# A change to a kernel

A Trainium2 kernel in raw Bass. Each change is traced through the code before it is run; then its result is given, and at the end why.

## The inputs

From the reference program:

~~~python
kernel_name = 'mk_gnn_preln_d4_gnn_r8_87c4cf'
~~~

The reference program's inputs, by name, type and shape:

~~~text
x: float32 [6250, 128]
src: int32 [206250]
dst: int32 [206250]
edge_attr_128: float32 [206250, 128]
edge_attr_2: float32 [206250, 2]
edge_weight: float32 [206250]
L1_gnn_mW1: float32 [258, 128]
L1_gnn_mb1: float32 [128]
L1_gnn_mW2: float32 [128, 128]
L1_gnn_mb2: float32 [128]
L1_gnn_uW1: float32 [256, 128]
L1_gnn_ub1: float32 [128]
L1_gnn_uW2: float32 [128, 128]
L1_gnn_ub2: float32 [128]
L1_gnn_gamma: float32 [128]
L1_gnn_beta: float32 [128]
L2_gnn_weight: float32 [128, 128]
L2_gnn_bias: float32 [128]
L3_gnn_W1: float32 [3, 128, 128]
L3_gnn_b1: float32 [3, 128]
L3_gnn_g1: float32 [3, 128]
L3_gnn_be1: float32 [3, 128]
L3_gnn_W2: float32 [3, 128, 128]
L3_gnn_b2: float32 [3, 128]
L3_gnn_g2: float32 [3, 128]
L3_gnn_be2: float32 [3, 128]
~~~

## The kernel

This version passes the check below. Parts that the changes do not touch are left out, as marked.

~~~python
from contextlib import ExitStack
import concourse.bass as bass
from concourse import mybir
FP32 = mybir.dt.float32
I32 = mybir.dt.int32
ALU = mybir.AluOpType
ACT = mybir.ActivationFunctionType
ENG = mybir.EngineType
NODES = 6250
EDGES = 206250
F = 128
P = 128
BLOCKS = -(-NODES // P)
LAST = NODES - (BLOCKS - 1) * P
TILES = -(-EDGES // P)
TG = -(-TILES // P)
EROWS = TG * P * P
BSTEPS = 35
STEPS = 1712
ESTEPS = BLOCKS * BSTEPS
SG = -(-STEPS // P)
TROWS = SG * P
# ... lines 23 to 37 left out
WN = 2
WCOLS = WN * BLOCKS
WPB = P // WN
WINDOWS = BLOCKS * WPB
WG = -(-WINDOWS // P)
# ... lines 43 to 46 left out
GROUPS = WPB // QW
HW = 8
HOTS = WPB // HW
# ... lines 50 to 52 left out
NP = BLOCKS * P
HALF = P // WN
RUN = HALF + 1
SUP = 2 * P
SUPS = EROWS // SUP
WCH = 5
WGC = WG // WCH
# ... lines 60 to 114 left out
assert WCH * WGC == WG and BODIES * U == STEPS and CHUNKS * CHUNK + 1 == BLOCKS and CHUNKS % 2 == 0 and EROWS >= EDGES + BSTEPS * P
assert TROWS >= max(ESTEPS, TILES + BLOCKS - 1) and STEPS % U == 0 and STEPS >= TILES + BLOCKS - 1
def build_gnn(nc, x, rec, dst_rows, ends, sup_ends, attr128, attr2, mW1, mb1, mW2, mb2, uW1, ub1, uW2, ub2, gamma, beta,
              W2g, bias2g, L3W1T, L3b1, L3g1, L3be1, L3W2T, L3b2, L3g2, L3be2, out):
    ctx = ExitStack()
    with ctx:
# ... lines 121 to 124 left out
        flag_tab = nc.dram_tensor("flag_tab", (1, 1), I32).ap()
        weight_mat = nc.dram_tensor("weight_mat", (BLOCKS, P, NP), FP32).ap()
        count_mat = nc.dram_tensor("count_mat", (BLOCKS, P, NP), BF16).ap()
        step_tab = nc.dram_tensor("step_tab", (2, AHEAD + TROWS), I32).ap()
        body_tab = nc.dram_tensor("body_tab", (2, BODIES + 1, 32), I32).ap()
# ... lines 130 to 138 left out
        BIG = sb("BIG", [P, 2 * NP])
# ... lines 140 to 157 left out
        BODY = sb("BODY", [P, 2, 32], I32)
# ... lines 159 to 162 left out
        IDX = sb("IDX", [P, 3, U], I32)
        QUAD_IDX = IDX[:, 0, :].rearrange("p (q u) -> p q u", u=QUAD)
        ACCB = ACC[:, :, 0:PARTS * F // 2].bitcast(BF16)
        STEP_IDX = D_[:, EQ * QUAD * P:EQ * QUAD * P + 3 * BSTEPS].bitcast(I32).rearrange("p (k s) -> p k s", s=BSTEPS)
# ... lines 167 to 172 left out
        TD = ACCf[:, 0:WG * SUP]
        RB = ACCf[:, 0:WG * WN * RUN * 3].rearrange("p (g j c r) -> p g j c r", j=WN, c=RUN, r=3)
        TJ = BIG[:, 0:WGC * SUPS].rearrange("p (k c) -> p k c", c=SUPS)
        DLBI = BIG[:, WGC * SUPS:(WGC + 1) * SUPS].bitcast(I32)
        DLB = BIG[:, (WGC + 1) * SUPS:(WGC + 2) * SUPS]
        LOF = BIG[:, 0:WG * P].rearrange("p (g j c) -> p g j c", j=WN, c=HALF)
        CODEF = BIG[:, WG * P:2 * WG * P].rearrange("p (g j c) -> p g j c", j=WN, c=HALF)
        WF = T1f[:, NP - WG * P:NP].rearrange("p (g j c) -> p g j c", j=WN, c=HALF)
        HOT = (1 + PARTS) * HW * WPAD // 2
        OH1_, at = of_big(NP, HOT)
        WST_, at = of_big(at, 2 * (2 + PARTS) * WPB * 2)
# ... lines 184 to 189 left out
        WST = WST_.bitcast(BF16).rearrange("p (a k w j) -> p a k w j", a=2, k=2 + PARTS, w=WPB)
        RELH0 = WG * WN * RUN * 3
        RELH = ACCf[:, RELH0:RELH0 + TROWS // 2].bitcast(BF16).rearrange("p (g c) -> p g c", c=P)
        AT = T1f[:, NP - SG * 2 * P:NP]
        ATv = AT.rearrange("p (g e c) -> p g e c", e=P, c=2)
        PT = BIG[:, 2 * NP - SG * PARTS * P:2 * NP].bitcast(BF16).rearrange("p (g k e) -> p g k e", k=2 * PARTS, e=P)
# ... lines 196 to 202 left out
        NODE = sb("NODE", [P, 12, F])
# ... lines 204 to 224 left out
        iotai = T1[:, 1, :].bitcast(I32)
# ... lines 226 to 248 left out
        w2i = early(WG, I32)
        wnode = early(WN * WG).rearrange("p (j g) -> p j g", g=WG)
        tw = early(WG)
        twi = early(WG, I32)
        wstart = early(WN * WG, I32).rearrange("p (j g) -> p j g", g=WG)
        held = early(WN * WG).rearrange("p (j g) -> p j g", g=WG)
        over = early(WG)
        flag = sb("flag", [1, 1], I32)
        WS = early(2 * WPB).rearrange("p (k w) -> p k w", w=WPB)
# ... lines 258 to 263 left out
        dlasti = early(TG, I32)
        dlast = early(TG)
        svec = sb("svec", [P, SG])
        sveci = early(SG, I32)
        bs = early(SG)
        dyn = early(2 * SG).rearrange("p (k g) -> p k g", k=2)
        ev = early(BLOCKS)
        eb = early(BLOCKS + 1)
        de = early(BLOCKS)
        own_row = early(2)
        b128 = early(SG)
        ts = early(SG)
        es = early(SG)
        bsi = early(SG, I32)
        esi = early(SG, I32)
        es2i = early(SG, I32)
# ... lines 280 to 285 left out
        RS = BIG[:, 2 * NP - SG * 3 * P:2 * NP].rearrange("p (g c r) -> p g c r", c=P, r=3)
        RELF = BIG[:, 0:SG * P].rearrange("p (g c) -> p g c", c=P)
        SRCF = BIG[:, SG * P:2 * SG * P].rearrange("p (g c) -> p g c", c=P)
        cmp = T2[:, 2 * SG * P:2 * SG * P + SG * (BLOCKS - 1)].rearrange("p (g b) -> p g b", b=BLOCKS - 1)
        assert 2 * SG * P + SG * (BLOCKS - 1) <= NP
# ... lines 291 to 298 left out
        rows_gathered, rel_ready = sem("step_rows_gathered"), sem("rel_rows_ready")
# ... lines 300 to 329 left out
        tw_ready, wstart_ready = sem("window_tile_ready"), sem("window_start_ready")
        chunk_in = [sem(f"window_chunk_then_gathered_rows_in{k}") for k in range(WCH)]
        wcode_ready, wturned, wcopied = sem("window_rows_ready"), sem("window_rows_turned"), sem("window_table_copied")
        td_counted = sem("window_tiles_counted")
# ... lines 334 to 355 left out
        (edges_ready, EDGES_READY), (edges_ps, EDGES_PS) = (cmp_ready, TG + 1), (tau_ready, 2)
# ... lines 357 to 363 left out
        gathered, GATHERED0 = chunk_in[0:QUADS], 16 * WGC * (WN + 1)
# ... lines 365 to 390 left out
        def wait_alone(eng, signal, value):
            eng.wait_ge(signal, value)
            eng.sem_inc(waits_passed, 1)
# ... lines 394 to 397 left out
        def registers(engine, row, i, top, lag=0, n=U):
            _, values = nc.values_load_multi_w_load_instructions(
                row[bass.ds(i, 1), AHEAD - lag:AHEAD - lag + n], engines=[engine], min_val=0, max_val=top,
                skip_runtime_bounds_check_because="computed on the chip, at most the last block or tile")
            return values
        def blk(array, c, nb):
            return array[:, bass.ds(c * CHUNK, nb), :]
        def cols(array, c, nb):
            return array[:, bass.ds(c * CHUNK * P, nb * P)]
# ... lines 407 to 468 left out
        def flag_of(engine, eng):
            eng.wait_ge(flag_out, 16)
            return nc.values_load(flag_tab[0:1, 0:1], engines=[engine], min_val=0, max_val=P * (WN * WG + BLOCKS))
# ... lines 472 to 482 left out
        def _(sp):
# ... lines 484 to 567 left out
            def attr_rows(i, q, first):
                sp.wait_ge(slots_free, i * U + (q + 1) * QUAD)
                for u in range(q * QUAD, (q + 1) * QUAD):
                    sp.dma_start(HE[:, u, F:2 * F], attr128[bass.ds(first[u], P), :]).then_inc(attr_in[q], 16)
            def attr_part(n, first):
# ... lines 573 to 575 left out
                sp.dma_start(HE[:, q * QUAD:q * QUAD + SIZES[r], F:2 * F],
                             attr128[bass.ds(first + r * QUAD * P, SIZES[r] * P), :].rearrange("(u p) f -> p u f", p=P)).then_inc(attr_in[q], 16)
# ... lines 578 to 614 left out
                        first = nc.values_load(BODYf[b:b + 1, 0:1], engines=[ENG.SP], min_val=0, max_val=EDGES,
                                               skip_runtime_bounds_check_because="computed on the chip, at most the number of edges where blocks have fixed steps")
                    if n < QN:
                        attr_part(n, first)
                    for k in WINDOW_LOADS.get(n, ()):
                        edge_window(k)
                    due(n, "x_row", x_row)
                    if n == 2 * QB:
                        sp.wait_ge(q_sb, C1 + 1)
                        layer_loads(0)
                sp.wait_ge(quad_summed, QN)
                for w in range(FW_FIRST + 1):
                    final_window(w)
                sp.wait_ge(group_summed, GROUPS0 + len(GROUPS_OF))
                final_window(FW_FIRST + 1)
                sp.wait_ge(node_free, ALL_NODE_USES)
                sp.wait_ge(xr_used, BLOCKS)
                final_window(FW_FIRST + 2)
                sp.dma_start(CIN[0], count_mat[0, :, :]).then_inc(cblk_in[0], 16)
                for w in range(FW_FIRST + 3, FWINS):
                    sp.wait_ge(fin_ps, FIN0 + 2 * FW_BEFORE[w] + 2)
                    final_window(w)
            def general_loads():
                with sp.Fori(0, BODIES) as i:
                    first = registers(ENG.SP, start_row, i, EROWS - P)
                    for q in range(0, QUADS, 2):
                        attr_rows(i, q, first)
                general_table(T1, sup_sb, C1 + 1)
                sp.wait_ge(s_ready, 4 * C1)
                layer_loads(0)
            two_ways(sp, overfull, edge_loads, general_loads)
            def general_tables():
                sp.wait_ge(layer_in, 128)
                layer_loads(1)
                layer_loads(2)
                general_table(H, h_ready, 4 * C1)
                for l in range(1, LAYERS):
                    general_table(H, gelu_done, l * BLOCKS)
            two_ways(sp, overfull, load_counts, general_tables)
            edges = (0, 16, 32, 44, BLOCKS - 1)
            for lo, hi in zip(edges, edges[1:]):
                sp.wait_ge(out_ready, hi)
                sp.dma_start(out[lo * P:hi * P, :].rearrange("(b p) f -> p b f", p=P), X[:, lo:hi, :]).then_inc(out_stored, 16)
            sp.wait_ge(out_ready, BLOCKS)
            sp.dma_start(out[(BLOCKS - 1) * P:NODES, :], X[0:LAST, BLOCKS - 1, :]).then_inc(out_stored, 16)
            sp.wait_ge(out_stored, 16 * len(edges))
        @block.gpsimd
        def _(pool):
            pool.iota(iotai[:, :], pattern=[[1, P]], base=0, channel_multiplier=0).then_inc(consts, 1)
            pool.memset(ones[:, :], 1.0).then_inc(consts, 1)
            pool.iota(sveci[:, :], pattern=[[P, SG]], base=0, channel_multiplier=1).then_inc(consts, 1)
            pool.memset(ident[:, :], 0.0).then_inc(ident_zero, 1)
            pool.wait_ge(ident_zero, 1)
            pool.affine_select(out=ident[:, :], in_=ident[:, :], compare_op=ALU.not_equal, fill=1.0, base=0,
                               pattern=[[-1, P]], channel_multiplier=1).then_inc(consts, 1)
            pool.memset(epsc[:, :], EPS).then_inc(consts, 1)
            pool.memset(SRC[:, TROWS:TROWS + U], 0).then_inc(consts, 1)
            pool.iota(w2i[:, :], pattern=[[WN * P, WG]], base=0, channel_multiplier=WN).then_inc(consts, 1)
            def chunk_of(j):
                return range(j * WGC, (j + 1) * WGC)
            for j in range(WCH):
                pool.wait_ge(tw_ready, j + 1)
# ... lines 677 to 682 stand in the diff
                                        bass.IndirectOffsetOnAxis(ap=esi[:, g:g + 1], axis=0)).then_inc(rows_gathered, 16)
# ... lines 684 to 696 stand in the diff
            def staged_block(b, par, i):
                at = bass.ds(b * WPB, WPB)
                over4 = lambda flat: flat.rearrange("p (w a) -> p w a", a=1).broadcast_to([P, WPB, 4])
                first = lambda k: WST[:, par, k, :, 0]
                wait_alone(pool, hot_ready, (b + 1) * HOTS)
                pool.tensor_copy(WST[:, par, 0, :, :], over4(LO[:, at]))
                pool.tensor_copy(WST[:, par, 1, :, :], over4(CODE[:, at]))
                pool.tensor_copy(WST[:, par, 2, :, :], over4(WW[:, at])).then_inc(part_staged, 1)
                wait_alone(pool, part_staged, b * 5 + 1)
                pool.tensor_tensor(WS[:, 0, :], WW[:, at], first(2), ALU.subtract).then_inc(part_staged, 1)
                wait_alone(pool, part_staged, b * 5 + 2)
                pool.tensor_copy(WST[:, par, 3, :, :], over4(WS[:, 0, :])).then_inc(part_staged, 1)
                wait_alone(pool, part_staged, b * 5 + 3)
                pool.tensor_tensor(WS[:, 1, :], WS[:, 0, :], first(3), ALU.subtract).then_inc(part_staged, 1)
                wait_alone(pool, part_staged, b * 5 + 4)
                pool.tensor_copy(WST[:, par, 4, :, :], over4(WS[:, 1, :])).then_inc(part_staged, 1)
                wait_alone(pool, part_staged, b * 5 + 5)
                pool.sem_inc(ws_ready, 1)
            def staged_blocks():
                block_pairs(pool, staged_block)
                pool.wait_ge(wsum_ps, BLOCKS + 2)
                pool.wait_ge(mat_out[0], 32 * 25)
                pool.wait_ge(mat_out[1], 32 * 24)
            def stage(col, q, staged):
                pool.tensor_copy(QUAD_IDX[:, q, :], SRC[:, bass.ds(col, QUAD)]).then_inc(staged, 1)
            def gathers(table, at, staged, slots, done):
                stage(0, 0, staged)
                with pool.Fori(0, BODIES) as i:
                    for q in range(QUADS):
                        stage(i * U + (q + 1) * QUAD, (q + 1) % QUADS, staged)
                        pool.wait_ge(staged, at * STAGED + (i * 4 + q + 1))
                        wait_alone(pool, slots, at * STEPS + (i * U + (q + 1) * QUAD))
                        for u in range(q * QUAD, (q + 1) * QUAD):
                            pool.indirect_dma_start(G[:, u % SLOTS, :], None, table,
                                                    bass.IndirectOffsetOnAxis(ap=QUAD_IDX[:, q, u % QUAD:u % QUAD + 1], axis=0)
                                                    ).then_inc(done[u % SLOTS], 16)
                wait_alone(pool, staged, (at + 1) * STAGED)
            def general(at):
                wait_alone(pool, general_out, (at + 1) * 32)
                gathers(tables[0], at, general_staged, general_slots, general_gathered)
            overfull = flag_of(ENG.Pool, pool)
            two_ways(pool, overfull, staged_blocks, lambda: general(0))
            def quad_gathers(i, q):
                wait_alone(pool, staged, i * QUADS + (q + 1))
                for u in range(QUAD):
                    pool.indirect_dma_start(G[:, q * QUAD + u, :], None, tables[1],
                                            bass.IndirectOffsetOnAxis(ap=QUAD_IDX[:, q, u:u + 1], axis=0)).then_inc(gathered[q], 16)
            def edge_gathers():
                for n in range(QN):
                    b, r, q = n // QB, n % QB, n % EQ
                    if r == 0:
                        pool.wait_ge(staged, b + 1)
                    if n >= EQ:
                        pool.wait_ge(rows_added, n - EQ + 1)
                    for u in range(SIZES[r]):
                        pool.indirect_dma_start(G[:, q * QUAD + u, :], None, tables[1],
                                                bass.IndirectOffsetOnAxis(ap=STEP_IDX[:, b % 3, r * QUAD + u:r * QUAD + u + 1], axis=0)).then_inc(gathered[q], 16)
            pool.sem_inc(acc_ready, 1)
            pool.wait_ge(table_out, TABLE_PIECES * 16)
            pool.sem_inc(idx_free, 1)
            def general_edges():
                pool.memset(ACC[:, :, :], 0.0).then_inc(general_init, 1)
# ... lines 759 to 764 left out
            def mean_hidden(c, nb):
                own = slice(c * CHUNK, c * CHUNK + nb)
                pool.tensor_tensor(ACC[:, own, 0:F], ACC[:, own, 0:F], rcnt[:, own].rearrange("p (b a) -> p b a", a=1).broadcast_to([P, nb, F]),
                                   ALU.mult).then_inc(s_ready, 1)
# ... lines 769 to 786 left out
            def next_parts():
# ... lines 788 to 793 left out
                for l in range(LAYERS - 1):
                    to = HP[(l + 1) % 2]
                    with pool.Fori(0, BLOCKS) as v:
# ... lines 797 to 800 left out
                        pool.tensor_tensor(REST, H[:, v, :], to[:, v, 0, :], ALU.subtract).then_inc(rest_step, 1)
# ... lines 802 to 804 left out
                        pool.tensor_tensor(to[:, v, 2, :], REST, to[:, v, 1, :], ALU.subtract).then_inc(parts_ready, 1)
# ... lines 806 to 813 left out
        def _(act):
            for s in copied:
                if s not in (q_sb, agg_sb, o_sb, sup_sb):
                    act.sem_inc(s, 1)
# ... lines 818 to 820 left out
            def relu_norm(n):
                act.wait_ge(norm_ready, n)
                def body(c, nb, par):
                    for j in range(nb):
                        b = c * CHUNK + j
                        last = act.activation(H[:, b, :], X[:, b, :], ACT.Relu, bias=nmr[:, bass.ds(b, 1)], scale=rstd[:, bass.ds(b, 1)])
# ... lines 827 to 838 left out
            for k in range(3 * SG):
                act.wait_ge(turned, k + 1)
                act.activation((SRC, REL, WT)[k % 3][:, k // 3 * P:(k // 3 + 1) * P], PS[k % 4][:, 0:P], ACT.Copy).then_inc(turn_copied, 1)
            act.activation(RELH, RELF, ACT.Copy).then_inc(relh_ready, 1)
            act.wait_ge(at_gathered, 16 * SG)
# ... lines 844 to 859 left out
            act.sem_inc(group_out, BANKS)
            act.sem_inc(count_out, BANKS)
            act.sem_inc(wsum_used, 2)
            def group_copies(b, par, i):
                act.wait_ge(mat_out[par], i * 32)
                act.wait_ge(wsum_ps, b + 1)
                for q in range(GROUPS):
                    act.wait_ge(group_ps, b * GROUPS + q + 1 + RING)
                    for k, to, done in ((0, CB[par], count_out), (1, WB[par], group_out)):
                        of = group_banks(q).rearrange("p (w z) -> p w z", z=WSLOT)[:, :, k * WCOLS:(k + 1) * WCOLS]
                        act.activation(
                            to.rearrange("p (h d) -> p h d", d=P)[:, :, q * QW * WN:(q + 1) * QW * WN].rearrange("p h (w j) -> p h w j", j=WN),
                            of.rearrange("p w (h j) -> p h w j", j=WN), ACT.Copy).then_inc(done, 1)
# ... lines 873 to 878 left out
            two_ways(act, overfull, copied_blocks, lambda: act.sem_inc(waits_passed, 1))
# ... lines 880 to 893 left out
            def stage(col, q):
                act.activation(QUAD_IDX[:, q, :], SRC[:, bass.ds(col, QUAD)], ACT.Copy).then_inc(staged, 1)
            def stage_block(b):
                act.activation(STEP_IDX[:, b % 3, :], SRC[:, b * BSTEPS:(b + 1) * BSTEPS], ACT.Copy).then_inc(staged, 1)
            def load_quad(step, q):
                act.dma_start(RELB[:, q, :], rel_tab[:, bass.ds(step * P, QUAD * P)].broadcast_to([P, QUAD * P])).then_inc(relb_in[q], 16)
                act.dma_start(A18[0:KA, q, :].rearrange("k (u e) -> k u e", e=P),
                              at_tab[bass.ds(step, QUAD), :, :].rearrange("u k e -> k u e")).then_inc(a18_in[q], 16)
            def attr_rows(i, q):
                first = registers(ENG.Activation, start_row, i, EROWS - P, -q * QUAD, QUAD)
                act.wait_ge(slots_free, i * U + (q + 1) * QUAD)
                for u in range(QUAD):
                    act.dma_start(HE[:, q * QUAD + u, F:2 * F], attr128[bass.ds(first[u], P), :]).then_inc(attr_in[q], 16)
# ... lines 907 to 1092 left out
        def _(pe):
# ... lines 1094 to 1098 left out
            pe.wait_ge(edges_ready, EDGES_READY)
            pe.matmul(PS[6][:, 0:BLOCKS], ones[:, :], ev[:, :], start=True, stop=True).then_inc(edges_ps, 1)
            for k in range(3 * SG):
                pe.wait_ge(rel_ready, k // 3 * 2 + min(k % 3 + 1, 2))
                if k >= 4:
                    pe.wait_ge(turn_copied, k - 3)
                of = (SRCF[:, k // 3, :], RELF[:, k // 3, :], RS[:, k // 3, :, 2])[k % 3]
                pe.transpose(PS[k % 4][:, 0:P], of, ident[:, :]).then_inc(turned, 1)
            for k in range(WCOPIES):
                pe.wait_ge(wcode_ready, min(k // 3 * 4 + 3, WG - 1) // WGC + 1)
                pe.wait_ge(turn_copied, 3 * SG)
# ... lines 1110 to 1116 left out
            pe.matmul(PS[7][0:1, 0:1], ones[:, 0:1], over[:, 0:1], start=True, stop=True).then_inc(over_ps, 1)
            pe.wait_ge(flag_out, 16)
            pe.wait_ge(wcopied, WCOPIES)
            pe.sem_inc(group_ps, RING)
# ... lines 1121 to 1171 left out
            def times(ready, offset, ps, sb_, arrayT, weights, pair, base=0, bias=None):
                def body(c, nb, par):
                    pe.wait_ge(ready, c + offset)
                    pe.wait_ge(sb_, base + c)
                    for j in range(nb):
# ... lines 1177 to 1179 left out
                        mm = pe.matmul(to, arrayT[:, bass.ds((c * CHUNK + j) * P, P)], weights, start=bias is None, stop=True)
# ... lines 1181 to 1183 left out
            pe.sem_inc(wsum_ps, 2)
# ... lines 1185 to 1192 left out
            def pq(c, nb, par):
# ... lines 1194 to 1196 left out
                for j in range(nb):
                    lhs = HT[:, bass.ds((c * CHUNK + j) * P, P)]
# ... lines 1199 to 1243 left out
            def times_w2(c, nb):
                pe.wait_ge(sT_sb, c + 2)
                pe.wait_ge(agg_sb, c + 1)
                for j in range(nb):
                    mm = pe.matmul(PS[2][:, j * P:(j + 1) * P], T2[:, bass.ds((c * CHUNK + j) * P, P)], mW2s[:, :], start=True, stop=True)
# ... lines 1249 to 1261 left out
            def times_u2(c, nb):
                pe.wait_ge(u_sb, c + 2)
                pe.wait_ge(o_sb, c + 1)
                for j in range(nb):
                    mm = pe.matmul(PS[5][:, j * P:(j + 1) * P], T2[:, bass.ds((c * CHUNK + j) * P, P)], uW2s[:, :], start=True, stop=True)
# ... lines 1267 to 1273 left out
            def times_wg(c, nb):
                pe.wait_ge(hT_sb, HT_SB["new", c])
                pe.wait_ge(sup_sb, c + 1)
                for j in range(nb):
                    mm = pe.matmul(PS[7][:, j * P:(j + 1) * P], HT[:, bass.ds((c * CHUNK + j) * P, P)], Wgs[:, :], start=True, stop=True)
# ... lines 1279 to 1504 left out
                    node_products(l, BLOCKS - 1)
                for b in range(BLOCKS, BLOCKS + 4):
                    node_products(LAYERS - 1, b)
            def general_layers():
                pe.wait_ge(layer_in, LAYERS * 128)
                for l in range(LAYERS):
                    step_sums(l + 2)
                    staggered(pe, tuple((lag, lambda v, par, _, body=body: body(v, par)) for lag, body in stages(l)))
            two_ways(pe, overfull, dense_layers, general_layers)
        @block.vector
        def _(dve):
            links = [0]
            def link(ins):
                ins.then_inc(link_done, 1)
                links[0] += 1
                dve.wait_ge(link_done, links[0])
            for s in (q_sb, agg_sb, o_sb, sup_sb):
                dve.sem_inc(s, 1)
            def per_block(body):
                with dve.Fori(0, BLOCKS // 7) as i:
                    for j in range(7):
                        body(i * 7 + j)
            def statistics(array, n, wait=None, base=None):
                if wait is None:
                    per_block(lambda b: dve.bn_stats(ST[:, b, :], array[:, b, :]).then_inc(stats_done, 1))
                wait_alone(dve, stats_done, n * BLOCKS)
                steps = (lambda: dve.tensor_tensor(MV[:, :, 0], ST[:, :, 1], ST[:, :, 4], ALU.add),
                         lambda: dve.tensor_tensor(MV[:, :, 1], ST[:, :, 1], ST[:, :, 4], ALU.subtract),
                         lambda: dve.tensor_tensor(ST[:, :, 2], ST[:, :, 2], ST[:, :, 5], ALU.add),
                         lambda: dve.scalar_tensor_tensor(MV[:, :, 1], MV[:, :, 1], 0.25, MV[:, :, 1], ALU.mult, ALU.mult),
                         lambda: dve.tensor_scalar(MV[:, :, 0], MV[:, :, 0], 0.5, None, ALU.mult),
                         lambda: dve.scalar_tensor_tensor(MV[:, :, 1], ST[:, :, 2], 1.0 / F, MV[:, :, 1], ALU.mult, ALU.add))
                for k, step in enumerate(steps):
                    step().then_inc(aggr_done, 1)
                    dve.wait_ge(aggr_done, ((n - 1) * len(steps) if base is None else base) + (k + 1))
            def rstds(n, std):
                dve.wait_ge(std_ready, std)
                dve.reciprocal(rstd[:, :], rstd[:, :]).then_inc(part_done, 1)
                dve.wait_ge(part_done, n)
                dve.scalar_tensor_tensor(nmr[:, :], MV[:, :, 0], -1.0, rstd[:, :], ALU.mult, ALU.mult).then_inc(norm_ready, 1)
            dve.memset(wc[:, :], 0.0).then_inc(a18_clear, 1)
            link(dve.memset(X[:, BLOCKS - 1, :], 0.0))
            dve.sem_inc(acc_ready, 1)
            dve.wait_ge(consts, 7)
            link(dve.tensor_copy(iota[:, :], iotai[:, :]))
            link(dve.tensor_copy(iotab[:, :], iotai[:, :]))
            link(dve.tensor_copy(svec[:, :], sveci[:, :]))
            link(dve.tensor_copy(wnode[:, 0, :], w2i[:, :]))
            dve.tensor_scalar(wnode[:, 1, :], wnode[:, 0, :], 1.0, None, ALU.add)
            dve.tensor_scalar(iotab1[:, :], iota[:, :], 1.0, None, ALU.add)
            dve.tensor_scalar(thrb[:, :], iota[:, 0:BLOCKS - 1], 1.0, float(P), ALU.add, ALU.mult)
            def chunk(array, k):
                return array[:, k * WGC:(k + 1) * WGC]
            dve.wait_ge(dlb_in, 16)
            link(dve.tensor_copy(DLB, DLBI))
            for k in range(WCH):
                for n in range(WGC):
                    g = k * WGC + n
                    last = dve.tensor_scalar(TJ[:, n, :], DLB, wnode[:, 0, g:g + 1], None, ALU.is_lt, ALU.add, accum_out=tw[:, g:g + 1])
                link(last)
                dve.tensor_copy(chunk(twi, k), chunk(tw, k)).then_inc(tw_ready, 1)
            dve.wait_ge(dlast_in, 16)
# ... lines 1567 to 1572 stand in the diff
                last = dve.tensor_scalar(cmp[:, g, :], thr[:, :], svec[:, g:g + 1], None, ALU.is_le, ALU.add, accum_out=dyn[:, 0, g:g + 1])
            link(last)
            link(dve.tensor_tensor(ts[:, :], svec[:, :], dyn[:, 0, :], ALU.subtract))
            dve.tensor_scalar(dyn[:, 1, :], ts[:, :], float(P), float(EROWS - P), ALU.mult, ALU.min)
# ... lines 1577 to 1598 stand in the diff
            link(dve.tensor_tensor(de[:, :], eb[:, 1:BLOCKS + 1], eb[:, 0:BLOCKS], ALU.subtract))
            for g in range(SG):
                last = dve.scalar_tensor_tensor(cmp[:, g, :], thr[:, :], svec[:, g:g + 1], de[:, 0:BLOCKS - 1], ALU.is_le, ALU.mult, accum_out=es[:, g:g + 1])
            link(dve.tensor_scalar(eb[:, 0:BLOCKS], de[:, :], float(BSTEPS * P), None, ALU.is_gt, ALU.add, accum_out=lates[:, :]))
            link(dve.tensor_scalar(late[:, 0:1], lates[:, :], 1.0, None, ALU.min))
            link(dve.scalar_tensor_tensor(es[:, :], ts[:, :], float(P), es[:, :], ALU.mult, ALU.add))
            link(dve.tensor_scalar(es[:, :], es[:, :], float(EROWS - P), None, ALU.min))
            link(dve.tensor_tensor(dyn[:, 0, :], dyn[:, 0, :], bs[:, :], ALU.subtract))
            link(dve.tensor_tensor(dyn[:, 1, :], dyn[:, 1, :], es[:, :], ALU.subtract))
            link(dve.scalar_tensor_tensor(bs[:, :], dyn[:, 0, :], late[:, 0:1], bs[:, :], ALU.mult, ALU.add))
            link(dve.scalar_tensor_tensor(es[:, :], dyn[:, 1, :], late[:, 0:1], es[:, :], ALU.mult, ALU.add))
            dve.tensor_scalar(b128[:, :], bs[:, :], float(P), None, ALU.mult)
# ... lines 1611 to 1624 stand in the diff
                link(dve.tensor_scalar(wmask[:, PARTS:PARTS + 1], svec[:, 0:1], float((j + 1) * 2 * PARTS), None, ALU.is_lt))
                link(dve.tensor_tensor(wmask[:, j:j + 1], wmask[:, j:j + 1], wmask[:, PARTS:PARTS + 1], ALU.mult))
            for j in range(PARTS):
                link(dve.tensor_copy(wpart[j][:, :], wc[:, :]))
                link(dve.tensor_tensor(wc[:, :], wc[:, :], wpart[j][:, :], ALU.subtract))
            link(dve.tensor_scalar(wc[:, :], wpart[0][:, :], wmask[:, 0:1], None, ALU.mult))
            link(dve.scalar_tensor_tensor(wc[:, :], wpart[1][:, :], wmask[:, 1:2], wc[:, :], ALU.mult, ALU.add))
            link(dve.scalar_tensor_tensor(w18[:, :], wpart[2][:, :], wmask[:, 2:3], wc[:, :], ALU.mult, ALU.add))
            def held_edges(j, k):
                dve.wait_ge(chunk_in[k], 16 * WGC * (j + 2))
                for g in range(k * WGC, (k + 1) * WGC):
                    own = RB[:, g, j, :, 1]
                    last = dve.tensor_scalar(own, own.bitcast(I32), wnode[:, j, g:g + 1], None, ALU.is_equal, ALU.add, accum_out=held[:, j, g:g + 1])
                link(last)
                if j + 1 < WN:
                    link(dve.tensor_tensor(chunk(tw, k), chunk(tw, k), chunk(held[:, j, :], k), ALU.add))
                    dve.tensor_copy(chunk(wstart[:, j + 1, :], k), chunk(tw, k)).then_inc(wstart_ready, 1)
            def attr_rest(k):
                dve.wait_ge(at_high, 2 * (k + 1))
# ... lines 1644 to 1656 stand in the diff
                for k in range(WCH):
                    if j:
                        held_edges(j, k)
                    part = slice(k * WGC, (k + 1) * WGC)
                    number = RB[:, part, j, 0:HALF, 0].bitcast(I32)
                    low, code = LOF[:, part, j, :], CODEF[:, part, j, :]
                    dve.tensor_scalar(low.bitcast(I32), number, P - 1, None, ALU.bitwise_and)
                    link(dve.tensor_scalar(code.bitcast(I32), number, 7, 1, ALU.logical_shift_right, ALU.logical_shift_left))
                    dve.tensor_copy(low, low.bitcast(I32))
                    dve.tensor_copy(WF[:, part, j, :], RB[:, part, j, 0:HALF, 2])
                    last = dve.scalar_tensor_tensor(code, code.bitcast(I32), float(j + 1), RB[:, part, j, 0:HALF, 1], ALU.add, ALU.mult)
                    if j == WN - 1:
                        last.then_inc(wcode_ready, 1)
            link(dve.tensor_scalar(held[:, :, :].rearrange("p j g -> p (j g)"), held[:, :, :].rearrange("p j g -> p (j g)"), HALF + 0.5, None, ALU.is_gt, ALU.add,
                                   accum_out=over[:, 0:1]))
            link(dve.tensor_tensor(over[:, 0:1], over[:, 0:1], lates[:, :], ALU.add))
            dve.sem_inc(over_ready, 1)
            dve.wait_ge(over_ps, 1)
            dve.tensor_copy(flag[:, :], PS[7][0:1, 0:1]).then_inc(flag_ready, 1)
            dve.wait_ge(wcopied, WCOPIES)
            def across(row, n):
                return row[:, 0:n].rearrange("p (a c j) -> p a c j", a=1, j=4).broadcast_to([P, HW, n // 4, 4])
            def along(par, k, g, n):
                return WST[:, par, k, g * HW:(g + 1) * HW, :].rearrange("p w (a j) -> p w a j", a=1).broadcast_to([P, HW, n // 4, 4])
            def four(to):
                return to.rearrange("p w (c j) -> p w c j", j=4)
            def added(b, par):
                dve.wait_ge(wsum_ps, b + 3)
                dve.tensor_tensor(X[:, b, :], X[:, b, :], PS[6 + par][:, 0:F], ALU.add).then_inc(wsum_used, 1)
            def block_statistics(b):
                wait_alone(dve, wsum_used, b + 3)
                dve.bn_stats(ST[:, b, :], X[:, b, :]).then_inc(stats_done, 1)
            def onehots(b, par, late):
                wait_alone(dve, ws_ready, b + 1)
                for g in range(HOTS):
                    k = g % HSLOTS
                    if late and g == HOTS // 2:
                        added(b - 2, par)
                    if late and g == HOTS // 2 + 1:
                        block_statistics(b - 2)
                    before = g - HSLOTS if g >= HSLOTS else (HOTS - 1 - g) // HSLOTS * HSLOTS + g - HOTS
                    if late or b * GROUPS + 2 * before >= 0:
                        dve.wait_ge(group_ps, b * GROUPS + (2 * before + 2 + RING))
                    dve.tensor_tensor(four(OH[k][:, 0, :, :]), across(iotab1, WPAD), along(par, 1, g, WPAD), ALU.is_equal).then_inc(hot_plain, 1)
                    dve.tensor_tensor(four(OA[:, k, :, :]), across(iotab, P), along(par, 0, g, P), ALU.is_equal)
                    dve.wait_ge(hot_plain, b * HOTS + g + 1)
                    for part in range(PARTS):
                        last = dve.tensor_tensor(four(OH[k][:, 1 + part, :, :]), four(OH[k][:, 0, :, :]), along(par, 2 + part, g, WPAD), ALU.mult)
                    last.then_inc(hot_ready, 1)
            def built_blocks():
                onehots(0, 0, False)
                onehots(1, 1, False)
                with dve.Fori(1, BLOCKS // 2) as i:
                    onehots(i * 2, 0, True)
                    onehots(i * 2 + 1, 1, True)
                onehots(BLOCKS - 1, 0, True)
                added(BLOCKS - 2, 1)
                added(BLOCKS - 1, 0)
                block_statistics(BLOCKS - 2)
                block_statistics(BLOCKS - 1)
            dve.sem_inc(hot_ready, 2 * HOTS)
            overfull = flag_of(ENG.DVE, dve)
            def onehot(i, u, weighted, slots=4, signal=general_hot):
                col = bass.ds(i * U + u, 1)
                if weighted:
                    return dve.scalar_tensor_tensor(D[u % slots], iota[:, :], REL[:, col], WT[:, col].broadcast_to([P, P]),
                                                    ALU.is_equal, ALU.mult).then_inc(signal, 1)
                return dve.tensor_scalar(D[u % slots], iota[:, :], REL[:, col], None, ALU.is_equal).then_inc(signal, 1)
# ... lines 1725 to 1761 left out
            def quad_first(i, q, second, third):
# ... lines 1763 to 1765 left out
                dve.tensor_scalar(DT[:, q % 2, :], RELB[:, q, :], svec[:, 0:1], None, ALU.is_equal).then_inc(dt_ready, 1)
# ... lines 1767 to 1772 left out
            def quad_onehots(i, q):
                rel = REL[:, bass.ds(i * U + q * QUAD, QUAD)].rearrange("p (u a) -> p u a", a=1).broadcast_to([P, QUAD, P])
                dve.tensor_tensor(D_[:, q * QUAD * P:(q + 1) * QUAD * P].rearrange("p (u d) -> p u d", d=P),
                                  iota[:, :].rearrange("p (a d) -> p a d", a=1).broadcast_to([P, QUAD, P]), rel, ALU.is_equal).then_inc(onehot_ready, 1)
# ... lines 1777 to 1800 left out
            def agg_out(c, nb):
                dve.wait_ge(agg_ps, c + 1)
                for j in range(nb):
                    b = c * CHUNK + j
                    last = dve.scalar_tensor_tensor(ACC[:, b, 0:F], bc["mb2"][:, :], cn[:, b:b + 1], PS[2][:, j * P:(j + 1) * P], ALU.mult, ALU.add)
# ... lines 1806 to 1820 left out
            def rstd_of(std):
                def body(c, nb):
# ... lines 1823 to 1825 left out
                    dve.scalar_tensor_tensor(nmr[:, own], MV[:, own, 0], -1.0, rstd[:, own], ALU.mult, ALU.mult).then_inc(norm_ready, 1)
                return body
            def t_scaled(c, nb):
                dve.wait_ge(std_ready, STD["t_normed", c])
                marks["scaled", c] = marked(dve.tensor_tensor(blk(T1, c, nb), blk(T1, c, nb), wide("gamma", nb), ALU.mult))
# ... lines 1831 to 1848 left out
            def general_way():
# ... lines 1850 to 1854 left out
                dve.tensor_tensor(cn[:, :], ACC[:, :, ONE], rcnt[:, :], ALU.mult).then_inc(acc_ready, 1)
# ... lines 1856 to 1882 left out
            def q_rest1(b):
                dve.wait_ge(q_high, PASSED + b + 1)
                dve.tensor_tensor(T1[:, b, :], T1[:, b, :], ACCB[:, b, 0:F], ALU.subtract).then_inc(q_rest, 1)
            def q_part3(b):
                dve.wait_ge(q_mid, PASSED + b + 1)
                dve.tensor_tensor(ACCB[:, b, 2 * F:3 * F], T1[:, b, :], ACCB[:, b, F:2 * F], ALU.subtract).then_inc(q_parts, 1)
            def dense_turned(n):
# ... lines 1890 to 1894 left out
                dve.tensor_scalar(DTB[:, q, cols], RELB[:, q, cols], svec[:, 0:1], None, ALU.is_equal).then_inc(dt_ready, 1)
# ... lines 1896 to 1903 left out
            def dense_onehots(n):
# ... lines 1905 to 1908 left out
                dve.tensor_tensor(D_[:, q * QUAD * P:(q * QUAD + size) * P].rearrange("p (u d) -> p u d", d=P),
                                  iota[:, :].rearrange("p (a d) -> p a d", a=1).broadcast_to([P, size, P]),
                                  REL[:, step:step + size].rearrange("p (u a) -> p u a", a=1).broadcast_to([P, size, P]), ALU.is_equal).then_inc(onehot_ready, 1)
# ... lines 1912 to 1924 left out
            def block_counts(b):
# ... lines 1926 to 1929 left out
                dve.tensor_tensor(cn[:, own], ACC[:, b, ONE:ONE + 1], rcnt[:, own], ALU.mult).then_inc(counts_ready, 1)
            def block_agg(b):
                dve.wait_ge(dsum_ps, SUM_USES["agg", b])
                dve.wait_ge(counts_ready, b + 1)
                dve.scalar_tensor_tensor(AGG_B, bc["mb2"][:, :], cn[:, b:b + 1], PS[3][:, 0:F], ALU.mult, ALU.add).then_inc(dsum_free, 1)
# ... lines 1935 to 1945 left out
            def block_x(b):
# ... lines 1947 to 1949 left out
                dve.scalar_tensor_tensor(ACC[:, b, 0:F], ACC[:, b, 0:F], MV[:, b, 0:1], bc["gamma"][:, :], ALU.subtract, ALU.mult)
                after(dve.reciprocal(rstd[:, own], rstd[:, own]))
                dve.scalar_tensor_tensor(H[:, b, :], ACC[:, b, 0:F], rstd[:, own], X_ROW[par], ALU.mult, ALU.add).then_inc(xr_used, 1)
# ... lines 1953 to 1955 left out
            def block_scale(b):
# ... lines 1957 to 1959 left out
                dve.scalar_tensor_tensor(nmr[:, own], MV[:, b, 0:1], -1.0, rstd[:, own], ALU.mult, ALU.mult).then_inc(xn_norm, 1)
            def final_chunks():
# ... lines 1962 to 1973 left out
                def final_scale(c, nb):
# ... lines 1975 to 1977 left out
                    dve.scalar_tensor_tensor(nmr[:, own], MV[:, own, 0], -1.0, rstd[:, own], ALU.mult, ALU.mult).then_inc(xn_norm, 1)
                def rest(c, nb):
                    own = slice(c * CHUNK, c * CHUNK + nb)
                    dve.wait_ge(part1, c + 1)
                    dve.tensor_tensor(ACC[:, own, 0:F], blk(H, c, nb), HP[0][:, own, 0, :], ALU.subtract).then_inc(part2, 1)
                def third_part(c, nb):
                    own = slice(c * CHUNK, c * CHUNK + nb)
                    dve.wait_ge(part3, c + 1)
                    dve.tensor_tensor(HP[0][:, own, 2, :], ACC[:, own, 0:F], HP[0][:, own, 1, :], ALU.subtract).then_inc(parts_ready, 1)
# ... lines 1987 to 2019 left out
            def stages(l, out_sum):
# ... lines 2021 to 2040 left out
                def norm_z(v, par, _):
# ... lines 2042 to 2044 left out
                    dve.tensor_scalar(NB_Z[par], NB_Z[par], MV[:, par, 0:1], rstd[:, par:par + 1], ALU.subtract, ALU.mult).then_inc(zn_ready, 1)
                def norm_y(v, par, _):
# ... lines 2047 to 2049 left out
                    dve.tensor_scalar(NB_Y[par], NB_Y[par], MV[:, 2 + par, 0:1], rstd[:, 2 + par:3 + par], ALU.subtract, ALU.mult).then_inc(y_normed, 1)
                    dve.wait_ge(y_normed, done(v))
                    dve.tensor_tensor(NB_Y[par], NB_Y[par], L_G2[l], ALU.mult).then_inc(y_scaled, 1)
# ... lines 2053 to 2070 left out
            def general_layers():
                dve.wait_ge(layer_in, LAYERS * 128)
                dve.wait_ge(h_ready, 4 * C1)
                for l in range(LAYERS):
                    def out_init(c, nb, par):
                        dve.tensor_tensor(blk(T1, c, nb), blk(H, c, nb), ACC[:, bass.ds(c * CHUNK, nb), F:2 * F], ALU.add).then_inc(agg_sb, 1)
# ... lines 2077 to 2086 left out
_INS = ["x", "rec", "dst_rows", "ends", "sup_ends", "edge_attr_128", "edge_attr_2", "L1_gnn_mW1", "L1_gnn_mb1", "L1_gnn_mW2", "L1_gnn_mb2",
        "L1_gnn_uW1", "L1_gnn_ub1", "L1_gnn_uW2", "L1_gnn_ub2", "L1_gnn_gamma", "L1_gnn_beta", "L2_gnn_weight", "L2_gnn_bias",
        "L3_gnn_W1", "L3_gnn_b1", "L3_gnn_g1", "L3_gnn_be1", "L3_gnn_W2", "L3_gnn_b2", "L3_gnn_g2", "L3_gnn_be2"]
def kernel(**inputs):
# ... lines 2091 to 2099 left out
    rec = np.empty((TG * P, P, 3), np.int32)
    flat = rec.reshape(EROWS, 3)
    flat[:, 0], flat[:, 1], flat[:, 2] = 0, FAR, 0
    flat[0:EDGES, 0], flat[0:EDGES, 1], flat[0:EDGES, 2] = src, dst, np.asarray(inputs["edge_weight"], np.float32).view(np.int32)
    dst_rows = flat[:, 1].reshape(SUPS, SUP)
    laid = {"rec": rec, "dst_rows": dst_rows, "ends": rec[:, P - 1, 1].reshape(TG, P).T, "sup_ends": dst_rows[:, SUP - 1].reshape(1, SUPS)}
# ... lines 2106 to 2119 left out
~~~

## The check

Each version is built for the chip and then run in the instruction-level simulator with its race detector on. The run must end, and the outputs must be finite and agree with the reference within bounds. A version can fail by a data race, a semaphore race, a deadlock, NaN or inf, wrong values, a read of memory that it has not written, or a refusal by the build. The simulator fills memory that was never written with NaN and refuses most reads of bytes that still belong to an earlier tile. The race detector takes semaphore waits and drains, with what follows from them, as order. Queue order serves between TensorE's matmuls and transposes, except in the row-tile case below; on another engine it does not order a compute instruction's write after an earlier compute instruction's read, whatever the distance. It also counts as data races, when nothing orders them, two engines on one PSUM bank and 32-partition quadrant, reads included; two matmuls from different row tiles of one tiling mode into one bank and quadrant; and two Pool instructions in which different Q7 cores both read or both write the same 16 partitions, the cores being counted from each operand's start partition. A wait on an engine's compute instruction covers its earlier compute instructions. Most reads of SBUF or PSUM bytes last written under another tensor's name are refused, padding included.

## Change 1, to the kernel above

~~~diff
--- before.py
+++ after.py
@@ -677,6 +677,14 @@
                 for g in chunk_of(j):
                     pool.indirect_dma_start(TD[:, g * SUP:(g + 1) * SUP].bitcast(I32), None, dst_rows, bass.IndirectOffsetOnAxis(ap=twi[:, g:g + 1], axis=0)
                                             ).then_inc(chunk_in[j], 16)
+            def half_runs(j):
+                for k in range(WCH):
+                    pool.wait_ge(wstart_ready, j * WCH + k + 1)
+                    for g in chunk_of(k):
+                        pool.indirect_dma_start(RB[:, g, j, :, :].rearrange("p c r -> p (c r)").bitcast(I32), None, rec.rearrange("t c r -> (t c) r"),
+                                                bass.IndirectOffsetOnAxis(ap=wstart[:, j, g:g + 1], axis=0)).then_inc(chunk_in[k], 16)
+            pool.wait_ge(td_counted, 1)
+            half_runs(0)
             pool.wait_ge(steps_ready, 1)
             for g in range(SG):
                 pool.indirect_dma_start(RS[:, g, :, :].rearrange("p c r -> p (c r)").bitcast(I32), None, rec.rearrange("t c r -> (t c) r"),
@@ -684,13 +692,8 @@
             for g in range(SG):
                 pool.indirect_dma_start(AT[:, g * 2 * P:(g + 1) * 2 * P], None, attr2.rearrange("e (c a) -> (e c) a", a=1),
                                         bass.IndirectOffsetOnAxis(ap=es2i[:, g:g + 1], axis=0)).then_inc(at_gathered, 16)
-            pool.wait_ge(td_counted, 1)
-            for j in range(WN):
-                for k in range(WCH):
-                    pool.wait_ge(wstart_ready, j * WCH + k + 1)
-                    for g in chunk_of(k):
-                        pool.indirect_dma_start(RB[:, g, j, :, :].rearrange("p c r -> p (c r)").bitcast(I32), None, rec.rearrange("t c r -> (t c) r"),
-                                                bass.IndirectOffsetOnAxis(ap=wstart[:, j, g:g + 1], axis=0)).then_inc(chunk_in[k], 16)
+            for j in range(1, WN):
+                half_runs(j)
             pool.sem_inc(slots_free, U)
             pool.sem_inc(general_slots, SLOTS)
             pool.wait_ge(wcopied, WCOPIES)
@@ -1567,6 +1570,22 @@
             link(dve.tensor_copy(dlast[:, :], dlasti[:, :]))
             for g in range(TG):
                 dve.tensor_scalar(cmp[:, g, :], thrb[:, :], dlast[:, g:g + 1], None, ALU.is_gt).then_inc(cmp_ready, 1)
+            dve.tensor_scalar(own_row[:, 0:1], svec[:, 0:1], 0.0, None, ALU.is_equal)
+            link(dve.tensor_scalar(own_row[:, 1:2], svec[:, 0:1], float(WPB), None, ALU.is_equal))
+            for k in range(WCH):
+                dve.wait_ge(chunk_in[k], 16 * WGC)
+                for n in range(WGC):
+                    g = k * WGC + n
+                    tile = TD[:, g * SUP:(g + 1) * SUP]
+                    last = dve.tensor_scalar(tile, tile.bitcast(I32), wnode[:, 0, g:g + 1], None, ALU.is_lt, ALU.add, accum_out=over[:, g:g + 1])
+                link(last)
+                link(dve.scalar_tensor_tensor(chunk(tw, k), chunk(tw, k), float(SUP), chunk(over, k), ALU.mult, ALU.add))
+                dve.tensor_copy(chunk(wstart[:, 0, :], k), chunk(tw, k)).then_inc(wstart_ready, 1)
+            dve.sem_inc(td_counted, 1)
+            even = ev[:, 0:BLOCKS - 1].rearrange("p (h k) -> p h k", k=2)
+            dve.tensor_scalar(even[:, :, 0], tw[:, 0:BLOCKS // 2], own_row[:, 0:1], None, ALU.mult)
+            dve.tensor_scalar(even[:, :, 1], tw[:, 0:BLOCKS // 2], own_row[:, 1:2], None, ALU.mult)
+            dve.tensor_scalar(ev[:, BLOCKS - 1:BLOCKS], tw[:, BLOCKS // 2:BLOCKS // 2 + 1], own_row[:, 0:1], None, ALU.mult).then_inc(edges_ready, 1)
             dve.wait_ge(tau_ready, 1)
             link(dve.scalar_tensor_tensor(thr[:, :], iota[:, 0:BLOCKS - 1], 1.0, PS[7][:, 0:BLOCKS - 1], ALU.add, ALU.add))
             for g in range(SG):
@@ -1577,22 +1596,7 @@
             link(dve.tensor_scalar(thr[:, :], iota[:, 0:BLOCKS - 1], 1.0, float(BSTEPS), ALU.add, ALU.mult))
             for g in range(SG):
                 last = dve.tensor_scalar(cmp[:, g, :], thr[:, :], svec[:, g:g + 1], None, ALU.is_le, ALU.add, accum_out=bs[:, g:g + 1])
-            dve.tensor_scalar(own_row[:, 0:1], svec[:, 0:1], 0.0, None, ALU.is_equal)
-            link(dve.tensor_scalar(own_row[:, 1:2], svec[:, 0:1], float(WPB), None, ALU.is_equal))
             link(dve.scalar_tensor_tensor(ts[:, :], bs[:, :], -float(BSTEPS), svec[:, :], ALU.mult, ALU.add))
-            for k in range(WCH):
-                dve.wait_ge(chunk_in[k], 16 * WGC)
-                for n in range(WGC):
-                    g = k * WGC + n
-                    tile = TD[:, g * SUP:(g + 1) * SUP]
-                    last = dve.tensor_scalar(tile, tile.bitcast(I32), wnode[:, 0, g:g + 1], None, ALU.is_lt, ALU.add, accum_out=over[:, g:g + 1])
-                link(last)
-                link(dve.scalar_tensor_tensor(chunk(tw, k), chunk(tw, k), float(SUP), chunk(over, k), ALU.mult, ALU.add))
-                dve.tensor_copy(chunk(wstart[:, 0, :], k), chunk(tw, k)).then_inc(wstart_ready, 1)
-            even = ev[:, 0:BLOCKS - 1].rearrange("p (h k) -> p h k", k=2)
-            dve.tensor_scalar(even[:, :, 0], tw[:, 0:BLOCKS // 2], own_row[:, 0:1], None, ALU.mult)
-            dve.tensor_scalar(even[:, :, 1], tw[:, 0:BLOCKS // 2], own_row[:, 1:2], None, ALU.mult)
-            dve.tensor_scalar(ev[:, BLOCKS - 1:BLOCKS], tw[:, BLOCKS // 2:BLOCKS // 2 + 1], own_row[:, 0:1], None, ALU.mult).then_inc(edges_ready, 1)
             dve.memset(eb[:, BLOCKS:BLOCKS + 1], float(EDGES))
             dve.wait_ge(edges_ps, EDGES_PS)
             link(dve.tensor_copy(eb[:, 0:BLOCKS], PS[6][:, 0:BLOCKS]))
@@ -1611,14 +1615,9 @@
             link(dve.tensor_copy(bsi[:, :], bs[:, :]))
             link(dve.tensor_copy(esi[:, :], es[:, :]))
             dve.tensor_scalar(es2i[:, :], es[:, :], 2.0, None, ALU.mult).then_inc(steps_ready, 1)
-            dve.sem_inc(td_counted, 1)
             dve.wait_ge(x_in, 32)
             statistics(X, 1)
             rstds(1, 1)
-            for g in range(SG):
-                dve.wait_ge(rows_gathered, 16 * SG)
-                dve.tensor_copy(SRCF[:, g, :], RS[:, g, :, 0].bitcast(I32)).then_inc(rel_ready, 1)
-                dve.tensor_scalar(RELF[:, g, :], RS[:, g, :, 1].bitcast(I32), b128[:, g:g + 1], None, ALU.subtract).then_inc(rel_ready, 1)
             dve.wait_ge(weights_in, 16 * 20)
             for j in range(PARTS):
                 link(dve.tensor_scalar(wmask[:, j:j + 1], svec[:, 0:1], float(j * 2 * PARTS), None, ALU.is_ge))
@@ -1644,13 +1643,14 @@
                 for c in range(2):
                     to = PT[:, :, c * PARTS + PARTS - 1, :] if k else ATv[:, :, :, c]
                     dve.tensor_tensor(to, ATv[:, :, :, c], PT[:, :, c * PARTS + k, :], ALU.subtract).then_inc(at_rest, 1)
-            held_edges(0, 0)
-            held_edges(0, 1)
+            for k in range(WCH):
+                held_edges(0, k)
+            for g in range(SG):
+                dve.wait_ge(rows_gathered, 16 * SG)
+                dve.tensor_copy(SRCF[:, g, :], RS[:, g, :, 0].bitcast(I32)).then_inc(rel_ready, 1)
+                dve.tensor_scalar(RELF[:, g, :], RS[:, g, :, 1].bitcast(I32), b128[:, g:g + 1], None, ALU.subtract).then_inc(rel_ready, 1)
             attr_rest(0)
-            held_edges(0, 2)
             attr_rest(1)
-            held_edges(0, 3)
-            held_edges(0, 4)
             dve.wait_ge(turned, 3 * SG)
             dve.wait_ge(relh_ready, 1)
             for j in range(WN):
~~~

### Trace

1. Hunks in diff order.
   - Pool: `half_runs(j)` is defined. `half_runs(0)` moves ahead of the `steps_ready` wait, together with the `td_counted` wait. It touches `RB`, `TD`, `wstart`, `chunk_in`, `wstart_ready`.
   - Pool: the old loop over j shrinks to `range(1, WN)`, placed after the `RS` and `AT` gathers.
   - DVE: the `own_row`, `TD` counting and `even`/`ev` block, now with `td_counted`, moves ahead of `tau_ready >= 1`.
   - DVE: the same block leaves its place between the `bs` loop and `memset(eb[:, BLOCKS:BLOCKS + 1])`, its `own_row` lines before `ts` and the rest after it.
   - DVE: the old `td_counted` increment and the `SRCF`/`RELF` loop are removed.
   - DVE: `held_edges(0, k)` runs for all k, then `SRCF`/`RELF`, then `attr_rest(0)` and `attr_rest(1)`.

2. Constants: BLOCKS 49, TG 13, SG 14, WG 25, WGC 5, WPB 64, RUN 65, SUP 256. `TD` is `ACCf` 0:6400 and `RB` is `ACCf` 0:9750, so they overlap. Can an early `RB` gather land on an uncounted tile? Chunk k waits `chunk_in[k] >= 80`, and `link(last)` waits for its counts. `td_counted` rises only after chunk 4, and Pool waits for it before `half_runs(0)`. This closes.

3. Counts in `chunk_in[k]`: 80 from `TD`, 160 after `half_runs(0)`, 240 after `half_runs(1)`. `held_edges(0,k)` waits for 160 and `held_edges(1,k)` for 240, and GATHERED0 is 80*3 = 240. `wstart_ready` reaches 5 from the first pass, then 10 from `held_edges(0,*)`. Pool waits for 1..5, then 6..10. The values agree.

4. Can Pool and DVE block each other? `half_runs(0)` needs only the moved DVE block, which needs the `TD` gathers that Pool issued earlier. DVE then needs PE for `tau_ready`, and raises `steps_ready` without a wait on the new gathers. `half_runs(1)` needs `held_edges(0,k)`, which needs `half_runs(0)`. No cycle shows. The SP weight loads are left out, so their waits cannot be traced.

5. `cmp_ready` now reaches 14 earlier, always after the 13 `cmp` increments from the same engine. PE waits `EDGES_READY` = 14 before reading `ev`. `own_row` is read after the `link` on its second column, which covers the first. `tw` is linked before `even` reads it. This closes.

6. `SRCF`/`RELF` occupy `BIG` 0:3584 and `RS` 7168:12544. `PT` covers the `RS` bytes, but ACT reaches its `at_gathered` wait only after 42 `turned` waits, which need `rel_ready`. DVE raises `rel_ready` before `attr_rest(0)`, so neither an overwrite nor a cycle arises. `LOF`/`CODEF` over `RELF`/`SRCF` follow `turned >= 3 * SG` and `relh_ready`.

7. Now the place the block left. Before, the order was: the loop over g writes `accum_out=bs[:, g:g + 1]`; then `own_row[:, 0:1]`; then `link(dve.tensor_scalar(own_row[:, 1:2], ...))`; then `link(... ts[:, :], bs[:, :], -float(BSTEPS), svec[:, :] ...)`. The `bs` loop has no `link(last)` of its own. The wait inside the `own_row` link covered the earlier instructions, so it ordered all 14 `bs` writes before `ts`.

8. After the change, what waits between `bs` and `ts`? The printed neighbours are:
   - g = 0 writes `bs[:, 0:1]`, with no increment.
   - g = 7 writes `bs[:, 7:8]`, with no increment.
   - g = 13 writes `bs[:, 13:14]`, assigned to `last`, with no increment.
   - Next, `link(dve.scalar_tensor_tensor(ts[:, :], bs[:, :], ...))` reads all 14 columns.
   
   The last wait before this read is the `link` on `thr`, which precedes every `bs` write. The wait inside the `ts` link comes after its read. The sibling loop that writes `dyn[:, 0, g:g + 1]` does have `link(last)` before its reader.

9. Could DVE queue order serve instead? The Trainium skill's VectorE page says the DRAIN does not make a same-engine read-after-write safe: a `[P,1]` statistic consumed by the very next operation was read stale without a semaphore. Here column 13 is written by the instruction directly in front of its reader, through the accumulator. The check takes waits and drains as order, and queue order serves only TensorE. The pair is unordered on every schedule.

10. Do the other removed waits leave gaps? `memset(eb[:, BLOCKS:BLOCKS + 1])` is followed by `edges_ps` and a `link` before `de`. `statistics` and `rstds` keep their own waits. The moved `SRCF` loop reads `b128`, written before the waits in `statistics`. Nothing else opens there.

11. Ranking: the `bs` to `ts` read-after-write on DVE is certain and met early, before `steps_ready`. The moved gathers and counts hold. The run is forecast to stop at an unordered write of `bs` against the read for `ts`, a data race. Wrong values would be only a later consequence.

Verdict before the run: it fails with a data race (chance of passing: 4 in 100).

### Result

The version failed with a data race.

~~~text
RaceCondition: Single-core race (core 0)
READ(NODE) without proper synchronization with prior op WRITE(NODE) which is DVE instruction #113, but this READ is only synchronized with DVE instructions through #112.
Prior Instruction I-26023 : DVE TensorScalarPtr wait:S[vector_link]>=27 out=[dt.float32@BIG_set+9856:[[12544, 128], [1, 48]], dt.float32@NODE_set+883:[[1536, 128], [1, 1]]] in=[dt.float32@NODE_set+698:[[1536, 128], [1, 48]], dt.float32@svec_set:[[14, 128], [1, 1]]] op0=AluOpType.is_le reverse0=False op1=AluOpType.add reverse1=False apply_transpose=False is_tensor_scalar_addr=False is_scalar_tensor_tensor=False is_tensor_tensor_scan=False negate_second_output=False 
Current Instruction I-26037 : DVE TensorScalarPtr out=[dt.float32@NODE_set+1089:[[1536, 128], [1, 14]]] in=[dt.float32@NODE_set+883:[[1536, 128], [1, 14]], -35, dt.float32@svec_set:[[14, 128], [1, 14]]] op0=AluOpType.mult reverse0=False op1=AluOpType.add reverse1=False apply_transpose=False is_tensor_scalar_addr=False is_scalar_tensor_tensor=True is_tensor_tensor_scan=False negate_second_output=False  update:S[vector_link]++1
~~~

## Trying a fix

Step 8 already found this fault. DVE instruction #113, I-26023, is the last pass of the `bs` loop, writing column NODE_set+883; I-26037 is the `ts` operation reading 14 columns there, synchronized only through #112. A completion wait between the loop and `ts` must replace the one moved with `own_row`.

~~~diff
--- before.py
+++ after.py
@@ -1597,4 +1597,5 @@
             for g in range(SG):
                 last = dve.tensor_scalar(cmp[:, g, :], thr[:, :], svec[:, g:g + 1], None, ALU.is_le, ALU.add, accum_out=bs[:, g:g + 1])
+            link(last)
             link(dve.scalar_tensor_tensor(ts[:, :], bs[:, :], -float(BSTEPS), svec[:, :], ALU.mult, ALU.add))
             dve.memset(eb[:, BLOCKS:BLOCKS + 1], float(EDGES))
~~~

`link(last)` puts the increment on the g = 13 instruction and waits for it, which covers the other 13 `bs` writes before `ts` reads them. The helper counts its own increments, so later link values stay consistent. `WF` over `AT` is still ordered by the `code` link. The remaining risk is a second fault hidden behind this stop, most likely a left-out wait affected by the later `SRCF`/`RELF` loop; the printed waits show no such cycle. Chance of passing: 85 in 100.

The patched version passed the check.

The run confirms that the wait closes the race and that nothing else stops the check; the patched version was not run on a chip. It cures the fault and keeps the whole change. The first try's reading "is the last pass of the `bs` loop" is false: I-26023 writes one column at +883, where I-26037's 14 columns begin, so it is the g = 0 pass. No other printed place needs mending.

## Why change 1 failed

The deciding rule is that DVE order does not synchronise a read after a write; it comes from the message and from the Trainium skill's VectorE page. Before the change, the wait inside the `own_row` link protected `ts`.

On a chip. That page reports stale reads on trn2 when a `[P,1]` statistic is used by the next op and when a just-written tail is copied. Column 13 has that adjacency, so harm on a chip is likely (not run). Column 0, the pair named, has intervening ops, which that page says removed the staleness it measured.

The trace in hindsight. The forecast before the run was right, by the real cause: steps 7 and 8 hold and decide the case. Recounted: SG is 14; `chunk_in` goes 80, 160, 240; `TD` ends at 6400, `RB` at 9750; `RS` starts at 7168; `cmp_ready` ends at 14. The trace stressed column 13, while the message names the column 0 write; both lie in the same unordered group. The pass of the patched version, with only `link(last)` added, settles the open doubts for the check: the SP weight loads that step 4 could not trace cause no deadlock there, and the earlier gathers and counts of steps 2 to 6 and the neighbours in step 10 hold.

To carry over. When a block holding DVE increments and waits is moved out from between DVE writes and their reader, check whether one of its waits was the only order for those writes. Here they are a loop's `accum_out` writes, whose `last` is assigned but never linked.
